# A change to a kernel

A Trainium2 kernel in raw Bass. Each change is traced through the code before it is run; then its result is given, and at the end why.

## The inputs

From the reference program:

~~~python
kernel_name = 'mk_adaln_attn_ffn_d2_seqx_r4_0ed9b6'
~~~

The reference program's inputs, by name, type and shape:

~~~text
x: float32 [4, 512, 512]
fside_BxSxS_0: float32 [4, 512, 512]
cond_512: float32 [4, 128]
L0_cond_w: float32 [512]
L0_cond_u: float32 [512]
L0_attn_Wq: float32 [512, 2048]
L0_attn_Wk: float32 [512, 2048]
L0_attn_Wv: float32 [512, 2048]
L0_attn_Wg: float32 [512, 48]
L0_attn_Wo: float32 [2048, 512]
L0_cond2_w: float32 [512]
L0_cond2_u: float32 [512]
L0_ffn_router_w: float32 [8, 512]
L0_ffn_gate_w: float32 [8, 352, 512]
L0_ffn_up_w: float32 [8, 352, 512]
L0_ffn_down_w: float32 [8, 512, 352]
L1_cond_w: float32 [512]
L1_cond_u: float32 [512]
L1_attn_w_attn: float32 [512, 1536]
L1_attn_b_attn: float32 [1536]
L1_attn_w_proj: float32 [512, 512]
L1_attn_b_proj: float32 [512]
L1_cond2_w: float32 [512]
L1_cond2_u: float32 [512]
L1_ffn_W0: float32 [2048, 512]
L1_ffn_bias0: float32 [2048]
L1_ffn_W1: float32 [512, 2048]
L1_ffn_bias1: float32 [512]
~~~

## The kernel

This version passes the check below. Parts that the changes do not touch are left out, as marked.

~~~python
from contextlib import ExitStack
import numpy as np
import concourse.bass as bass
from concourse import mybir
ALU = mybir.AluOpType
ACT = mybir.ActivationFunctionType
AX = mybir.AxisListType.X
F32 = mybir.dt.float32
F16 = mybir.dt.float16
BF16 = mybir.dt.bfloat16
I32 = mybir.dt.int32
P = 128
B, T, C = 4, 512, 512
CC = C // P
TT = T // P
# ... lines 16 to 27 left out
E, I = 8, 352
# ... lines 29 to 33 left out
WSCALE = 64.0
class Tally:
    def __init__(self, sem, start=0):
        self.sem, self.n, self.base = sem, start, 0
# ... lines 38 to 50 left out
class Core:
    def __init__(self, nc, ctx, dram):
        self.nc, self.ctx, self.d = nc, ctx, dram
    def sem(self, name):
        return self.nc.alloc_semaphore(name=name)
# ... lines 56 to 78 left out
class Wkv:
# ... lines 80 to 116 left out
    def act_prepare(self, act, tile, u, loads):
        act.wait_ge(self.loaded[tile], loads * 16)
        if not isinstance(u, int) or u >= self.raws:
            act.wait_ge(self.s["euk"], u - (self.raws - 1))
        act.activation(self.raw(u)[:], self.kt[tile][:], ACT.Exp).then_inc(self.s["ek_raw"], 1)
    def act_log(self, act, u, slot, b, n, stores):
# ... lines 123 to 125 left out
        act.activation(self.nl[slot][:, 1, :], self.backward_sum(u, 0), ACT.Ln,
                       scale=self.constant("omd", b, n)).then_inc(self.s["ln"], 1)
# ... lines 128 to 213 left out
def guarded_log(dve, out, la, lsig):
    return dve.scalar_tensor_tensor(out=out, in0=la, scalar=LOG_GUARD, in1=lsig, op0=ALU.max, op1=ALU.add)
def conditioned(dve, out, num, fomd, inverse):
    return dve.scalar_tensor_tensor(out=out, in0=num, scalar=fomd, in1=inverse, op0=ALU.mult, op1=ALU.mult)
def wkv_setup(k):
    nc, d, ctx = k.nc, k.d, k.ctx
    UNITS = CC * LAYERS
    names = ("decay", "omd", "beyond", "eu", "cap", "fomd")
    k.wkv = {n: ctx.enter_context(nc.sbuf_tensor("wk_" + n, [P, B, UNITS], F32)) for n in names}
    with ExitStack() as tmp:
# ... lines 224 to 229 left out
        less, inv = sb("less", [P, B, UNITS]), sb("inv", [P, B, UNITS])
# ... lines 231 to 278 left out
def layer0_attn(k):
# ... lines 280 to 283 left out
    with ExitStack() as ctx:
# ... lines 285 to 296 left out
        sg = sb("sg", [P, T])
        yf = sb("yf", [P, T])
        y16 = [sb(f"y16_{i}", [P, 2, CC, T], F16) for i in range(2)]
        of = sb("of", [P, T])
# ... lines 301 to 347 left out
        wkv = Wkv(k, ctx, "wkv0", 2, PER, decays=psd[:, 0:DECAYS],
                  front={"units": CC, "raw": psv, "fwd": banks[:, 0:2, :], "bwd": [psq[0][:], psq[1][:]]})
# ... lines 350 to 398 left out
        with nc.Block() as block:
            @block.sync
            def _(sp):
# ... lines 402 to 404 left out
                def keep(h):
                    sp.dma_start(kept[h], w16[:, h % 2]).then_inc(s[f"w_kept{h % 2}"], 16)
# ... lines 407 to 587 left out
            def _(act):
# ... lines 589 to 606 left out
                def y_log(n):
                    out = front_sg if n < CC else sg[:]
                    act.wait_ge(s["x_loaded"], n * 16 + 16)
                    if n:
                        act.wait_ge(s["yf"], n)
                    act.activation(out, xc[:], ACT.Exp, scale=-1.0).then_inc(s["sig_step"], 1)
                    act.wait_ge(s["sig_step"], n + 1)
                    act.activation(out, out, ACT.Ln, bias=1.0).then_inc(s["sig"], 1)
                def late_log(m):
# ... lines 616 to 622 left out
                    act.activation(y, xc[:] if m < LATE else acc[:, c, :], ACT.Exp,
                                   scale=-1.0).then_inc(s["sig_step"], 1)
                    act.wait_ge(s["sig_step"], n + 1)
                    act.activation(y, y, ACT.Ln, bias=1.0).then_inc(s["sig"], 1)
                def late_invert(m):
                    y = k.yr[:, m // CC, m % CC, :]
                    act.wait_ge(s["lsum"], B * CC + m + 1)
                    act.activation(y, y, ACT.Exp, scale=-1.0).then_inc(s["inv"], 1)
                def y_invert(n):
                    out = front_sg if n < CC else sg[:]
                    act.wait_ge(s["lsum"], n + 1)
                    act.activation(out, out, ACT.Exp, scale=-1.0).then_inc(s["inv"], 1)
                def y_high(b, c):
                    act.wait_ge(s["yf"], b * CC + c + 1)
                    act.activation(y16[b % 2][:, 0, c, :], yf[:], ACT.Copy).then_inc(s["yhi"], 1)
# ... lines 638 to 642 left out
                act.activation(wg[:], wg[:], ACT.Copy, scale=WSCALE).then_inc(s["wg64"], 1)
# ... lines 644 to 661 left out
                def gates(b):
                    act.wait_ge(s["gates_raw"], b + 1)
                    act.activation(gate_raw[:], psv[:, 0:TT * 3 * H0].rearrange("p (t n) -> p t n", t=TT), ACT.Exp,
                                   scale=-1.0 / WSCALE).then_inc(s["gates_step"], 1)
                    act.wait_ge(s["gates_step"], b * 2 + 1)
                    act.activation(gate_raw[:], gate_raw[:], ACT.Ln, bias=1.0).then_inc(s["gates_step"], 1)
                    act.wait_ge(s["gates_step"], b * 2 + 2)
                    act.activation(gate_raw[:], gate_raw[:], ACT.Exp, scale=-1.0).then_inc(s["gates_sig"], 1)
                def exps(g):
                    for bank, tiles in BANK_TILES0:
                        act.wait_ge(s["nmax"], g * 3 + bank + 1)
                        if bank == 2:
                            act.wait_ge(s["cmp_step"], g * CMP_STEPS + 2)
                            act.activation(ec, sc2[:], ACT.Exp).then_inc(s["cmp_e"], 1)
                        for j in tiles:
# ... lines 677 to 679 left out
                            act.activation(window_exp(j), wcols(sw, j), ACT.Exp, bias=nmax[:, 1, j:j + 1],
                                           scale=-1.0, accum_out=sums[:, 2, n:n + 1]).then_inc(s["expd"], 1)
                def take_v(g):
                    act.wait_ge(s["vproj"], g + 1)
                    act.activation(v[:, g % 2].rearrange("p t n -> p (t n)"), psv[:], ACT.Copy,
                                   scale=1.0 / WSCALE).then_inc(s["v_sb"], 1)
# ... lines 686 to 894 left out
            def _(dve):
                def log_sum(n, u):
                    terms = front_sg if n < CC else sg[:]
                    dve.wait_ge(s["sig"], n + 1)
                    dve.wait_ge(wkv.s["ln"], u + 1)
                    guarded_log(dve, terms, wkv.nl[0][:, 1, :], terms).then_inc(s["lsum"], 1)
                def late_sum(m):
                    y = k.yr[:, m // CC, m % CC, :]
                    dve.wait_ge(s["sig"], B * CC + m + 1)
# ... lines 904 to 908 left out
                    guarded_log(dve, y, late_terms(m)[1], y).then_inc(s["lsum"], 1)
                def late_condition(m):
                    b, c = divmod(m, CC)
                    y = k.yr[:, b, c, :]
                    dve.wait_ge(s["inv"], B * CC + m + 1)
# ... lines 914 to 923 left out
                def condition(n):
                    b, c = divmod(n, CC)
                    dve.wait_ge(s["inv"], n + 1)
                    if n:
                        dve.wait_ge(s["ylo"], n)
                    conditioned(dve, yf[:], wkv.nl[0][:, 0, :], wkv.constant("fomd", b, c * LAYERS),
                                front_sg if n < CC else sg[:]).then_inc(s["yf"], 1)
# ... lines 931 to 964 left out
                def softmax(g, between):
# ... lines 966 to 969 left out
                    for bank, tiles in BANK_TILES0:
                        dve.wait_ge(s["scores"], g * 3 + bank + 1)
                        for j in tiles:
                            dve.tensor_reduce(nmax[:, 0, j:j + 1], cols(ps, j), AX, ALU.max, negate=True)
                            i = dve.tensor_tensor_reduce(out=wcols(sw, j), in0=win(ps, j), in1=wcols(wmask, j),
                                                         scale=-1.0, scalar=3.0e38, op0=ALU.add, op1=ALU.min,
# ... lines 976 to 1089 left out
class ExpertWeights:
    def __init__(self, k, ctx):
        self.gate_up = ctx.enter_context(k.nc.sbuf_tensor("gate_up", [P, E, 2, CC, I], F32))
        self.down = ctx.enter_context(k.nc.sbuf_tensor("down", [P, E, KI, C], F32))
        self.loaded = [k.sem(f"expert_loaded{e}") for e in range(E)]
# ... lines 1095 to 1111 left out
def moe_route(k, w):
    nc, d = k.nc, k.d
    with ExitStack() as ctx:
# ... lines 1115 to 1118 left out
        first = sb("first", [P, E])
# ... lines 1120 to 1122 left out
        prior = sb("prior", [P, P])
# ... lines 1124 to 1141 left out
        s = {n: k.sem("mr_" + n) for n in ("const", "rows_ps", "rows", "math", "sums", "exp", "slots", "scattered")}
        with nc.Block() as block:
# ... lines 1144 to 1169 left out
            def _(act):
# ... lines 1171 to 1177 left out
                act.activation(diff[:], diff[:], ACT.Exp).then_inc(s["exp"], 1)
# ... lines 1179 to 1200 left out
            def _(dve):
                dve.wait_ge(s["const"], 8)
                step = Tally(k.sem("mr_step"))
                def then(ins):
                    dve.wait_ge(step.sem, step.inc(ins))
# ... lines 1206 to 1235 left out
def moe_experts(k, w, w1):
    nc, d = k.nc, k.d
    with ExitStack() as ctx:
# ... lines 1239 to 1242 left out
        sg = sb("sg", [P, I])
# ... lines 1244 to 1253 left out
        s = {n: k.sem("me_" + n) for n in (
            "experts", "x0", "x1", "x_ps", "xT", "gate", "up", "sig_step", "sig", "gated", "a", "a_pad", "a_ps", "aT", "down", "y", "stored0",
            "stored1")}
        last = SLOT_TILES - 1
        LAYER = 2
        UNITS = B * CC
        SCANS = 3
        wkv = Wkv(k, ctx, "wkv2", 2, 2, raws=2)
# ... lines 1262 to 1265 left out
        with nc.Block() as block:
# ... lines 1267 to 1353 left out
            def _(act):
# ... lines 1355 to 1357 left out
                def sigmoid(j):
# ... lines 1359 to 1361 left out
                    act.activation(sg[:], psg[:, 0:I], ACT.Exp, scale=-1.0).then_inc(s["sig_step"], 1)
                    act.wait_ge(s["sig_step"], j * 2 + 1)
                    act.activation(sg[:], sg[:], ACT.Ln, bias=1.0).then_inc(s["sig_step"], 1)
                    act.wait_ge(s["sig_step"], j * 2 + 2)
                    act.activation(sg[:], sg[:], ACT.Exp, scale=-1.0).then_inc(s["sig"], 1)
# ... lines 1367 to 1394 left out
            def _(dve):
                dve.memset(a[:], 0.0).then_inc(s["a_pad"], 1)
                dve.wait_ge(s["a_pad"], 1)
                def mul(j):
                    dve.wait_ge(s["sig"], j + 1)
                    dve.tensor_tensor(gs[:], sg[:], psg[:, 0:I], ALU.mult).then_inc(s["gated"], 1)
# ... lines 1401 to 1437 left out
class Layer1Weights:
    KINDS = 3
    def __init__(self, k, ctx):
        self.k = k
        self.w16 = []
        self.s = {n: k.sem("w1_" + n) for n in ("raw", "w64", "whi", "wlo")}
# ... lines 1444 to 1454 left out
    def act_split(self, act, raw, p):
        act.wait_ge(self.s["raw"], p * 16 + 16)
        act.activation(raw[:], raw[:], ACT.Copy, scale=WSCALE).then_inc(self.s["w64"], 1)
# ... lines 1458 to 1472 left out
def layer1_attn(k, w, early):
    nc, d = k.nc, k.d
    with ExitStack() as ctx:
# ... lines 1476 to 1484 left out
        xm = sb("xm", [P, CC, T])
# ... lines 1486 to 1490 left out
        nlc = sb("nlc", [P, 2, T])
        nl0 = sb("nl0", [P, CC, 2, T])
        sg = sb("sg", [P, 2, T])
        yf = sb("yf", [P, T])
        y16 = sb("y16", [P, 2, CC, T], F16)
        ynext = sb("ynext", [P, 2, CC, T], F16)
        qkf = sb("qkf", [P, 2, T])
# ... lines 1498 to 1513 left out
        pso = ctx.enter_context(nc.psum_tensor("ps1_o", [P, 512], F32))
# ... lines 1515 to 1520 stand in the diff
            "bq", "qproj", "q", "q_hi", "kproj", "k", "k_hi", "qk_low", "parts_out", "stacked", "vproj", "vf", "vhi", "vlo", "scores", "nmax", "expd",
            "turned", "thi", "tlo", "pv", "rsum", "o", "ot_ps", "ot_hi", "ot_lo", "proj", "x3", "x3_loaded", "x3_stored")}
        SCALE = float(np.float32(1.0) / np.sqrt(np.float32(D1)))
        PARTS = ((0, 0), (0, 1), (1, 0))
        wkv = Wkv(k, ctx, "wkv3", 1, 1)
# ... lines 1526 to 1528 left out
        UNITS = 2 * CC
# ... lines 1530 to 1537 left out
        def cols(t, j, lo=0, hi=None):
            bank, c0 = score_columns(j)
            hi = P * (j + 1) if hi is None else hi
            return t[bank][:, c0 + lo:c0 + hi] if isinstance(t, list) else t[:, bank, c0 + lo:c0 + hi]
        def chunk_after(b, q, n):
            return (b + (q + n) // CC) % B, (q + n) % CC
        def pieces(q):
            first = EARLY_PIECES + 3 * q
# ... lines 1546 to 1551 stand in the diff
            return pso if co % 2 else psp
        def bank_of(i):
            return ps[1][i % 2] if i < 2 * TT else pso
        def x2_tile(i):
            b, t = divmod(i, TT)
            return (xm if b else x3)[:, :, t * P:(t + 1) * P]
        def y_of(n):
            return y16 if isinstance(n, int) and n < CC else ynext
        with nc.Block() as block:
            @block.sync
            def _(sp):
# ... lines 1563 to 1570 stand in the diff
                    sp.wait_ge(s["x2"], b * TT + TT)
                    sp.dma_start(d["x2"][b].rearrange("c p n -> p c n"), (xm if b else x3)[:]).then_inc(s["x2_stored"], 16)
# ... lines 1573 to 1578 stand in the diff
                    sp.wait_ge(s["x3_stored"], b * 16)
                    sp.dma_start(x3[:], x).then_inc(s["x3_loaded"], 16)
# ... lines 1581 to 1591 left out
                def ff_terms(c):
                    if c == 0:
                        sp.wait_ge(s["x_loaded"], LOADS * 32)
                        sp.wait_ge(s["yf"], (B - 1) * CC + AHEAD)
# ... lines 1596 to 1599 left out
                    sp.dma_start(nlc[:], d["numlog"][3, 0, c]).then_inc(s["f_x"], 16)
                def batch(b, first):
                    for q in range(CC):
# ... lines 1603 to 1607 left out
                        if not final(b):
                            bn, cn = chunk_after(b, q, AHEAD + 1)
                            xg(bn, cn, b * CC + q + (AHEAD + 1))
                        if q == 0 and not first:
                            store(b - 1)
                        if first and q < 2:
                            keep(q + 2)
                            if q == 0:
                                take_x1(3)
# ... lines 1617 to 1621 left out
                            sp.dma_start(y16[:], ynext[:]).then_inc(s["y_here"], 16)
                sp.dma_start(x3[:], d["x1"][0].rearrange("c p n -> p c n")).then_inc(s["x1_first"], 16)
# ... lines 1624 to 1640 stand in the diff
                    batch(b, False)
                batch(B - 1, False)
# ... lines 1643 to 1648 left out
            def _(pool):
                def y_low(c, n):
                    pool.wait_ge(s["yhi"], n + 1)
                    y = y_of(n)
                    pool.tensor_tensor(y[:, 1, c, :], yf_of(n), y[:, 0, c, :], ALU.subtract).then_inc(s["ylo"], 1)
# ... lines 1654 to 1656 left out
                def qk_low(n, kind):
                    pool.wait_ge(s["k_hi" if kind else "q_hi"], n + 1)
                    pool.tensor_tensor(qk16[:, kind, 1], qkf[:, kind], qk16[:, kind, 0],
                                       ALU.subtract).then_inc(s["qk_low"], 1)
                def gather(i):
                    if i >= 2 * TT:
# ... lines 1663 to 1669 stand in the diff
                def low_piece(p):
                    if p < CC * w.KINDS:
                        w.pool_low(pool, raw, p)
                    else:
                        wp_low(p - CC * w.KINDS)
                for i in range(2 * TT):
# ... lines 1676 to 1685 stand in the diff
                def batch(b, first):
                    for q in range(CC):
# ... lines 1688 to 1694 left out
                        if first:
                            low_piece(pieces(q)[0])
                        if first and q == 0:
                            for i in range(3 * TT, 4 * TT):
                                gather(i)
# ... lines 1700 to 1703 left out
                        if first and len(pieces(q)) > 1:
                            low_piece(pieces(q)[1])
# ... lines 1706 to 1714 left out
                        if first and len(pieces(q)) > 2:
                            low_piece(pieces(q)[2])
# ... lines 1717 to 1726 left out
            def _(act):
                def y_log(n, side):
# ... lines 1729 to 1743 stand in the diff
                def take_q(n, q):
                    act.wait_ge(s["qproj"], n + 1)
                    act.activation(qkf[:, 0], psp[:], ACT.Identity, bias=bq[:, q:q + 1],
                                   scale=SCALE / WSCALE).then_inc(s["q"], 1)
                    act.wait_ge(s["q"], n + 1)
                    act.activation(qk16[:, 0, 0], qkf[:, 0], ACT.Copy).then_inc(s["q_hi"], 1)
                def take_k(n, q):
                    act.wait_ge(s["kproj"], n + 1)
                    act.activation(qkf[:, 1], psp[:], ACT.Identity, bias=bqk[:, 1, q:q + 1],
                                   scale=1.0 / WSCALE).then_inc(s["k"], 1)
                    act.wait_ge(s["k"], n + 1)
                    act.activation(qk16[:, 1, 0], qkf[:, 1], ACT.Copy).then_inc(s["k_hi"], 1)
# ... lines 1756 to 1761 left out
                def exps(h, i):
                    for bank, tiles in BANK_TILES:
                        act.wait_ge(s["nmax"], h * 3 + bank + 1)
                        for j in tiles:
                            act.activation(cols(ef[:, i % 2], j), cols(ps[i % 2], j), ACT.Exp,
                                           bias=nmax[:, i % 2, j:j + 1],
                                           accum_out=sums[:, i % 2, j:j + 1]).then_inc(s["expd"], 1)
                def turned_high(h, i):
                    for bank, width in ((0, 512), (1, 512), (2, 256)):
                        act.wait_ge(s["turned"], h * 3 + bank + 1)
                        act.activation(t16[:, i % 2, 0, bank, 0:width], ps[i % 2][bank][:, 0:width],
# ... lines 1773 to 1780 stand in the diff
                    elif p < CC * w.KINDS + CC:
                        c = p - CC * w.KINDS
                        act.wait_ge(w.s["wlo"], CC * w.KINDS)
                        if c:
                            act.wait_ge(s["wp_lo"], c)
                        act.dma_start(wp_raw, d["wp1"][:, c]).then_inc(s["wp_raw"], 16)
                def split_piece(p):
                    if p < CC * w.KINDS:
                        w.act_split(act, raw, p)
                    else:
                        c = p - CC * w.KINDS
                        act.wait_ge(s["wp_raw"], c * 16 + 16)
                        act.activation(wp_raw, wp_raw, ACT.Copy, scale=WSCALE).then_inc(s["wp64"], 1)
                        act.wait_ge(s["wp64"], c + 1)
                        act.activation(wp16[:, 0, c], wp_raw, ACT.Copy).then_inc(s["wp_hi"], 1)
                def ff_log(c):
                    act.wait_ge(s["f_x"], c * 32 + 32)
                    act.activation(sg[:, 0, :], xc[:], ACT.Exp, scale=-1.0).then_inc(s["f_step"], 1)
                    act.wait_ge(s["f_step"], c + 1)
                    act.activation(sg[:, 0, :], sg[:, 0, :], ACT.Ln, bias=1.0).then_inc(s["f_sig"], 1)
                def ff_invert(c):
                    act.wait_ge(s["f_lsum"], c + 1)
                    act.activation(sg[:, 0, :], sg[:, 0, :], ACT.Exp, scale=-1.0).then_inc(s["f_inv"], 1)
# ... lines 1804 to 1807 left out
                def ff_split(c):
                    act.wait_ge(s["f_raw"], c * 16 + 16)
# ... lines 1810 to 1823 stand in the diff
                exps(0, 0)
                y_invert(CC, 0)
                y_high(0, CC)
                def batch(b, first):
                    for q in range(CC):
                        it = b * CC + q
                        for i in range(HPC):
                            h = b * H1 + (q * HPC + i)
# ... lines 1832 to 1845 stand in the diff
                                if more:
                                    take_q(it + 1, (q + 1) % CC)
                            if i == 1:
                                if more:
                                    take_k(it + 1, (q + 1) % CC)
                                if late:
                                    y_log(it + AHEAD, (q + AHEAD) % 2)
                                elif final(b):
                                    ff_log(q)
                                else:
                                    y_invert(it + AHEAD, (q + AHEAD) % 2)
# ... lines 1857 to 1861 left out
                            if i == 2:
                                if q == CC - 1 and more:
                                    act.wait_ge(s["y_here"], b * 16 + 32)
                                if late:
                                    y_invert(it + AHEAD, (q + AHEAD) % 2)
                                elif final(b):
                                    ff_invert(q)
                                else:
                                    y_high((q + AHEAD) % CC, it + AHEAD)
# ... lines 1871 to 1877 left out
                            if i == 3 and late:
                                y_high(AHEAD % CC, AHEAD)
                            if first and i < len(pieces(q)):
                                split_piece(pieces(q)[i])
# ... lines 1882 to 1895 left out
            def _(pe):
                def move(i):
                    pe.wait_ge(s["weighted"], i + 1)
                    if i >= 2 * TT:
                        pe.wait_ge(s["o"], i - 2 * TT)
                    elif i >= 2:
                        pe.wait_ge(s["x2"], i - 1)
                    for c in range(CC):
                        mm = pe.transpose(bank_of(i)[:, c * P:(c + 1) * P], got[:, i % (2 * TT), c * P:(c + 1) * P], k.ident[:])
                    mm.then_inc(s["moved"], 1)
                def project_qk(n, q, kind):
                    if isinstance(n, int) and CC // 2 <= n < CC:
                        pe.wait_ge(w.s["wlo"], n * w.KINDS + kind + 1)
                    for c in range(CC):
                        if isinstance(n, int) and n + kind == 0:
# ... lines 1911 to 1915 left out
                def project_v(n, q):
                    if isinstance(n, int) and CC // 2 <= n < CC:
                        pe.wait_ge(w.s["wlo"], n * w.KINDS + 3)
                    for t in range(TT):
                        for c in range(CC):
                            for m, (yp, wpart) in enumerate(PARTS):
                                mm = pe.matmul(psp[:, t * P:(t + 1) * P], y16[:, yp, c, t * P:(t + 1) * P],
                                               w16[q][:, wpart, 2, c, :], start=c + m == 0,
# ... lines 1924 to 1929 stand in the diff
                        products = [(qk16[0:D1, 0, m], qk16[0:D1, 1, n]) for m, n in PARTS]
# ... lines 1931 to 1936 stand in the diff
                                          start=n == 0, stop=False)
                            mm = pe.matmul(cols(ps[i % 2], j, P * j), k.ident_b[:], k.causal_b[:],
# ... lines 1939 to 1949 left out
                def values(h, q, i):
                    if not (isinstance(h, int) and h == 0):
                        pe.wait_ge(s["o"], h)
                    if isinstance(h, int) and h < 2 * TT:
                        pe.wait_ge(s["x2"], 2 * TT + h + 1)
# ... lines 1955 to 1968 left out
                def output(co, bank=psp):
                    for c in range(CC):
                        for n, (op, wpart) in enumerate(PARTS):
# ... lines 1972 to 1983 stand in the diff
                def batch(b, first):
                    for q in range(CC):
                        it = b * CC + q
                        qn = (q + 1) % CC
                        for i in range(HPC):
# ... lines 1989 to 1991 left out
                            if last_output:
                                pe.wait_ge(s["wp_lo"], CC)
                                pe.wait_ge(s["vf"], it + 2)
# ... lines 1995 to 2001 stand in the diff
                                scores(h + 1, q, i + 1)
# ... lines 2003 to 2008 stand in the diff
                                else:
# ... lines 2010 to 2039 left out
                            if first and h < 2 * TT:
                                move(2 * TT + h)
# ... lines 2042 to 2048 left out
                pe.wait_ge(s["tlo"], B * H1 * 3)
# ... lines 2050 to 2058 left out
            def _(dve):
                def numlog(n):
                    return nl0[:, n] if isinstance(n, int) and n < CC else nlc[:]
                def log_sum(n, side):
# ... lines 2063 to 2074 stand in the diff
                    dve.wait_ge(s["vproj"], n + 1)
                    if not (isinstance(n, int) and n == 0):
# ... lines 2077 to 2087 left out
                def turned_low(h, i):
                    for bank, width in ((0, 512), (1, 512), (2, 256)):
                        dve.wait_ge(s["thi"], h * 3 + bank + 1)
                        dve.tensor_tensor(t16[:, i % 2, 1, bank, 0:width], ps[i % 2][bank][:, 0:width],
                                          t16[:, i % 2, 0, bank, 0:width], ALU.subtract).then_inc(s["tlo"], 1)
                    if not isinstance(h, int) or h >= 2:
# ... lines 2094 to 2105 left out
                def output(b, co, bank=psp):
                    dve.wait_ge(s["proj"], b * CC + co + 1)
                    if co == 0:
                        dve.wait_ge(s["biased"], b * 2 + 2)
# ... lines 2110 to 2116 stand in the diff
                    dve.wait_ge(s["moved"], i + 1)
                    if i % TT == 0:
                        if i < TT:
                            dve.wait_ge(s["x1_first"], 16)
                        else:
                            dve.wait_ge(s["x1_here"], 16 * (i // TT))
                    x = x2_tile(i)
                    dve.tensor_tensor(x, bank_of(i)[:].rearrange("p (c n) -> p c n", c=CC), x, ALU.add).then_inc(s["x2"], 1)
                def add_bias(b, first):
                    if isinstance(b, int):
                        dve.wait_ge(s["x2"], TT)
                        dve.wait_ge(s["x2_stored"], 16)
                    else:
                        dve.wait_ge(s["x3_loaded"], b * 16)
                    for co in range(first, first + 2):
                        i = dve.tensor_scalar(x3[:, co, :], x3[:, co, :], bp[:, co:co + 1], None, ALU.add)
# ... lines 2133 to 2150 stand in the diff
                condition(CC, 0, 1, 0)
                def batch(b, first):
                    for q in range(CC):
                        it = b * CC + q
                        for i in range(HPC):
                            h = b * H1 + (q * HPC + i)
                            last_output = i == 3 and q == 0 and not first
                            if last_output:
# ... lines 2159 to 2171 stand in the diff
                            if last_output:
                                output(b - 1, 2)
# ... lines 2174 to 2176 left out
                            if final(b) and i == 1:
                                dve.wait_ge(s["f_sig"], q + 1)
                                guarded_log(dve, sg[:, 0, :], nlc[:, 1, :], sg[:, 0, :]).then_inc(s["f_lsum"], 1)
                            if final(b) and i == 2:
                                dve.wait_ge(s["f_inv"], q + 1)
                                conditioned(dve, early.y[:, q], nlc[:, 0, :],
                                            wkv.constant("fomd", 0, column(q)), sg[:, 0, :]).then_inc(s["f_y"], 1)
                            if i == late and not final(b):
                                log_sum(it + AHEAD, (q + AHEAD) % 2)
                            if i == 1 + late and not final(b):
                                condition(it + AHEAD, (q + AHEAD) % 2, *chunk_after(b, q, AHEAD))
# ... lines 2188 to 2212 left out
def layer1_ffn(k, w, early):
    nc, d = k.nc, k.d
    with ExitStack() as ctx:
# ... lines 2216 to 2227 left out
        yf = sb("yf", [P, CC, T])
# ... lines 2229 to 2236 left out
        s = {n: k.sem("f_" + n) for n in (
# ... lines 2238 to 2241 left out
        UNITS = (B - FIRST) * CC
        wkv = Wkv(k, ctx, "wkvf", UNITS, 0, raws=UNITS, apart=nl, scans=scans)
# ... lines 2244 to 2253 left out
        with nc.Block() as block:
            @block.sync
            def _(sp):
# ... lines 2257 to 2261 left out
                def load_x(b):
# ... lines 2263 to 2265 left out
                    sp.dma_start(xt[:, b % 2], xsrc).then_inc(s["x_loaded" if b else "x0_loaded"], 16)
                def load_nl(b):
                    if b:
                        sp.wait_ge(s["y"], b * CC)
                    sp.dma_start(nl[:], d["numlog"][3, b].rearrange("c p m n -> p c m n")).then_inc(s["nl_loaded"], 16)
# ... lines 2271 to 2299 left out
            def _(act):
                def high(i):
                    act.wait_ge(s[f"raw{(i - 1) % 3}"], 16 * ((i - 1) // 3 + 1))
                    act.activation(split_piece(i, 0), raw_piece(i), ACT.Copy, scale=WSCALE).then_inc(s["hi"], 1)
                def sigmoid(b):
                    act.wait_ge(s["x_loaded"], b * 16)
                    for c in range(CC):
                        act.activation(yf[:, c, :], xt[:, b % 2, c, :], ACT.Exp, scale=-1.0).then_inc(s["sig_step"], 1)
                    for c in range(CC):
                        act.wait_ge(s["sig_step"], b * CC + c + 1)
                        act.activation(yf[:, c, :], yf[:, c, :], ACT.Ln, bias=1.0).then_inc(s["sig"], 1)
                def invert(b):
                    for c in range(CC):
                        act.wait_ge(s["lsum"], b * CC + c + 1)
                        act.activation(yf[:, c, :], yf[:, c, :], ACT.Exp, scale=-1.0).then_inc(s["inv"], 1)
                def logs(b):
                    for c in range(CC):
                        u = (b - FIRST) * CC + c
                        act.wait_ge(wkv.s["den"], u + 1)
                        act.activation(nl[:, c, 1, :], nl[:, c, 1, :], ACT.Ln,
                                       scale=wkv.constant("omd", *unit(u))).then_inc(wkv.s["ln"], 1)
                def gelu(b, n):
                    act.wait_ge(s["hid"], b * NF + n + 1)
                    act.activation(h[:, n, :], psh[n % 4][:], ACT.Gelu, bias=b0[:, n:n + 1],
                                   scale=1.0 / WSCALE).then_inc(s["gelu"], 1)
                def output(b, co):
# ... lines 2326 to 2328 left out
                    act.activation(e16[:, co % 2, :], pse[co % 2][:], ACT.Identity, bias=b1[:, co:co + 1],
                                   scale=1.0 / WSCALE).then_inc(s["e16"], 1)
# ... lines 2331 to 2396 left out
            def _(dve):
# ... lines 2398 to 2402 left out
                def condition(b):
                    if b:
                        dve.wait_ge(s["hid"], b * NF)
                    if b < FIRST:
                        dve.wait_ge(s["nl_loaded"], b * 16)
                    for c in range(CC):
                        dve.wait_ge(s["sig"], b * CC + c + 1)
                        if b >= FIRST:
                            dve.wait_ge(wkv.s["ln"], (b - FIRST) * CC + c + 1)
                        guarded_log(dve, yf[:, c, :], nl[:, c, 1, :], yf[:, c, :]).then_inc(s["lsum"], 1)
                    for c in range(CC):
                        dve.wait_ge(s["inv"], b * CC + c + 1)
                        if b >= FIRST:
                            dve.wait_ge(wkv.s["num"], (b - FIRST) * CC + c + 1)
                        conditioned(dve, y[:, c, :], nl[:, c, 0, :], wkv.constant("fomd", b, c * LAYERS + LAYER),
                                    yf[:, c, :]).then_inc(s["y"], 1)
# ... lines 2419 to 2447 left out
def rotation():
    half = D0 // 2
    inv = np.float32(1.0) / np.float32(10000.0) ** (np.arange(half, dtype=np.float32) / np.float32(half))
# ... lines 2451 to 2453 left out
    scale = np.float32(D0 ** -0.5)
# ... lines 2455 to 2515 left out
~~~

## The check

Each version is built for the chip and then run in the instruction-level simulator with its race detector on. The run must end, and the outputs must be finite and agree with the reference within bounds. A version can fail by a data race, a semaphore race, a deadlock, NaN or inf, wrong values, a read of memory that it has not written, or a refusal by the build. The simulator fills memory that was never written with NaN and refuses most reads of bytes that still belong to an earlier tile.

## Change 1, to the kernel above

~~~diff
--- before.py
+++ after.py
@@ -1515,6 +1515,7 @@
         psp = ctx.enter_context(nc.psum_tensor("ps1_p", [P, 512], F32))
         first_nl = [k.sem(f"a1_first_nl{c}") for c in range(CC)]
         gathered = [k.sem(f"a1_gathered{b}") for b in range(B)]
+        first_rows = [k.sem(f"a1_first_rows{t}") for t in range(TT)]
         s = {n: k.sem("a1_" + n) for n in (
             "f_raw", "f_64", "f_hi", "f_lo", "f_x", "f_step", "f_sig", "f_lsum", "f_inv", "f_y", "x1_first", "x1_here", "weighted", "moved", "x2", "x2_stored", "wp_raw", "wp64", "wp_hi", "wp_lo",
             "fixed", "biased", "x_loaded", "sig_step", "sig", "lsum", "inv", "yf", "yhi", "ylo", "y_here",
@@ -1546,6 +1547,8 @@
             return range(first, min(first + 3, CC * w.KINDS + CC))
         def yf_of(n):
             return ef[:, 1 - n // 3, n % 3] if isinstance(n, int) and n < CC else yf[:]
+        def sg_of(side):
+            return sg[:, side, :] if side < 2 else qkf[:, side - 2, :]
         def final(b):
             return isinstance(b, int) and b == B - 1
         def out_bank(co):
@@ -1563,8 +1566,7 @@
                 def xg(b, c, n):
                     x = d["x2"][bass.ds(b, 1), c].rearrange("a p n -> (a p) n")
                     nl = d["numlog"][2, bass.ds(b, 1), c].rearrange("a p m n -> (a p) m n")
-                    if not (isinstance(n, int) and n == CC):
-                        sp.wait_ge(s["yf"], n)
+                    sp.wait_ge(s["yf"], n)
                     sp.dma_start(xc[:], x).then_inc(s["x_loaded"], 16)
                     sp.dma_start(nlc[:], nl).then_inc(s["x_loaded"], 16)
                 def keep(b):
@@ -1573,6 +1575,8 @@
                 def take_x1(b):
                     if b >= 2:
                         sp.wait_ge(s["x2_stored"], b * 16)
+                    if b == 2:
+                        sp.wait_ge(s["sig"], CC + 1)
                     sp.dma_start(xm[:], d["x1"][b].rearrange("c p n -> p c n")).then_inc(s["x1_here"], 16)
                 def residual(b):
                     x = d["x2"][bass.ds(b, 1)].rearrange("a c p n -> p (a c) n")
@@ -1624,17 +1628,19 @@
                 for c in range(CC):
                     sp.dma_start(nl0[:, c], d["numlog"][2, 0, c]).then_inc(first_nl[c], 16)
                     if c == 0:
-                        take_x1(1)
+                        for t in range(TT):
+                            sp.wait_ge(first_rows[t], 16)
+                take_x1(1)
                 sp.dma_start(bqk[:], d["bqkv1"]).then_inc(s["fixed"], 16)
                 sp.dma_start(bv[:], d["bv1"].partition_broadcast(P)).then_inc(s["fixed"], 16)
                 sp.dma_start(bp[:], d["bp1"]).then_inc(s["fixed"], 16)
+                for m in range(2):
+                    sp.dma_start(nlc[:, m], d["numlog"][2, 1, 0, :, m]).then_inc(s["x_loaded"], 16)
                 keep(0)
-                keep(1)
-                sp.wait_ge(s["x2_stored"], 32)
-                xg(1, 0, CC)
-                take_x1(2)
                 for kind in range(2):
                     stack(0, 0, kind)
+                keep(1)
+                take_x1(2)
                 xg(1, 1, CC + 1)
                 batch(0, True)
                 with sp.Fori(1, B - 1) as b:
@@ -1663,7 +1669,7 @@
                         pool.wait_ge(s["moved"], i - 2 * TT + 1)
                     pool.indirect_dma_start(got[:, i % (2 * TT), :], None, d["slot_y"],
                                             bass.IndirectOffsetOnAxis(ap=k.slot[:, i:i + 1], axis=0)
-                                            ).then_inc(gathered[i // TT], 16)
+                                            ).then_inc(first_rows[i] if i < TT else gathered[i // TT], 16)
                 def wp_low(c):
                     pool.wait_ge(s["wp_hi"], c + 1)
                     pool.tensor_tensor(wp16[:, 1, c], wp_raw, wp16[:, 0, c], ALU.subtract).then_inc(s["wp_lo"], 1)
@@ -1676,10 +1682,13 @@
                     gather(i)
                 for n in range(CC):
                     y_low(n, n)
-                    gather(2 * TT + n)
                 pool.wait_ge(s["ylo"], CC)
                 pool.sem_inc(s["y_here"], 16)
+                gather(2 * TT)
+                gather(2 * TT + 1)
                 qk_low(0, 0)
+                gather(2 * TT + 2)
+                gather(2 * TT + 3)
                 qk_low(0, 1)
                 v_low(0, 0)
                 y_low(0, CC)
@@ -1729,15 +1738,19 @@
                     if isinstance(n, int) and n < CC:
                         x = x3[:, n, :]
                         act.wait_ge(s["x2"], TT)
+                    elif isinstance(n, int) and n == CC:
+                        x = xm[:, 0, :]
+                        act.wait_ge(s["x2"], 2 * TT)
+                        act.wait_ge(s["x_loaded"], 32)
                     else:
                         x = xc[:]
                         act.wait_ge(s["x_loaded"], n * 32 - 32 * (CC - 1))
-                    act.activation(sg[:, side, :], x, ACT.Exp, scale=-1.0).then_inc(s["sig_step"], 1)
+                    act.activation(sg_of(side), x, ACT.Exp, scale=-1.0).then_inc(s["sig_step"], 1)
                     act.wait_ge(s["sig_step"], n + 1)
-                    act.activation(sg[:, side, :], sg[:, side, :], ACT.Ln, bias=1.0).then_inc(s["sig"], 1)
+                    act.activation(sg_of(side), sg_of(side), ACT.Ln, bias=1.0).then_inc(s["sig"], 1)
                 def y_invert(n, side):
                     act.wait_ge(s["lsum"], n + 1)
-                    act.activation(sg[:, side, :], sg[:, side, :], ACT.Exp, scale=-1.0).then_inc(s["inv"], 1)
+                    act.activation(sg_of(side), sg_of(side), ACT.Exp, scale=-1.0).then_inc(s["inv"], 1)
                 def y_high(c, n):
                     act.wait_ge(s["yf"], n + 1)
                     act.activation(y_of(n)[:, 0, c, :], yf_of(n), ACT.Copy).then_inc(s["yhi"], 1)
@@ -1773,8 +1786,6 @@
                                        ACT.Copy).then_inc(s["thi"], 1)
                 act.preload_act_table_set("natural_log_exp_and_others")
                 wkv.act_load(act, 0, 0, 0, None)
-                y_log(0, 0)
-                wkv.act_prepare(act, 0, 0, 1)
                 def load_piece(p):
                     if p < CC * w.KINDS:
                         w.act_load(act, raw, p)
@@ -1810,14 +1821,19 @@
                     act.activation(wp_raw, wp_raw, ACT.Copy, scale=WSCALE).then_inc(s["f_64"], 1)
                     act.wait_ge(s["f_64"], c + 1)
                     act.activation(early.w0[:, 0, c], wp_raw, ACT.Copy).then_inc(s["f_hi"], 1)
+                y_log(0, 0)
+                y_log(1, 1)
                 for n in range(CC):
-                    if n + 1 < CC:
-                        y_log(n + 1, (n + 1) % 2)
-                    y_invert(n, n % 2)
-                    y_high(n, n)
+                    y_invert(n, n)
+                    if n:
+                        y_high(n - 1, n - 1)
+                    if n + 2 < CC:
+                        y_log(n + 2, n + 2)
+                y_high(CC - 1, CC - 1)
                 load_piece(EARLY_PIECES)
                 act.wait_ge(s["bq"], 1)
                 take_q(0, 0)
+                wkv.act_prepare(act, 0, 0, 1)
                 take_k(0, 0)
                 v_high(0, 0)
                 y_log(CC, 0)
@@ -1832,14 +1848,14 @@
                             late = first and q == 0
                             if final(b) and i == 0:
                                 ff_raw(q)
-                            if first and i and i - 1 < len(pieces(q)):
-                                load_piece(pieces(q)[i - 1] + 1)
                             if i == 1 and (q or not first):
                                 ot_high(it - 1, (q - 1) % CC)
                             more = not final(b) or q + 1 < CC
                             turned_high(h, i)
                             if more or i + 1 < HPC:
                                 exps(h + 1, i + 1)
+                            if first and i and i - 1 < len(pieces(q)):
+                                load_piece(pieces(q)[i - 1] + 1)
                             if i == 0:
                                 if not late and not final(b):
                                     y_log(it + AHEAD, (q + AHEAD) % 2)
@@ -1924,6 +1940,7 @@
                                                stop=c == CC - 1 and m == 2)
                     mm.then_inc(s["vproj"], 1)
                 def scores(h, q, i):
+                    had_bank = not isinstance(h, int) or h >= 2
                     if isinstance(h, int) and h == 0:
                         products = ((qkf[0:D1, 0], qkf[0:D1, 1]),)
                     elif i == 0:
@@ -1931,6 +1948,8 @@
                     else:
                         products = ((stacks[0:SROWS, q % 2, 0, i], stacks[0:SROWS, q % 2, 1, i]),)
                     for bank, tiles in BANK_TILES:
+                        if had_bank:
+                            pe.wait_ge(s["tlo"], h * 3 + (bank - 5))
                         for j in tiles:
                             for n, (a, b) in enumerate(products):
                                 pe.matmul(cols(ps[i % 2], j), a[:, j * P:(j + 1) * P], b[:, 0:P * (j + 1)],
@@ -1972,12 +1991,16 @@
                             mm = pe.matmul(bank[:], wp16[:, wpart, c, co * P:(co + 1) * P], ot16[:, op, c, :],
                                            start=c + n == 0, stop=c == CC - 1 and n == 2)
                     mm.then_inc(s["proj"], 1)
-                for i in range(2 * TT):
+                for i in range(TT):
                     move(i)
                 project_qk(0, 0, 0)
                 pe.wait_ge(s["y_here"], 16)
+                move(TT)
+                move(TT + 1)
                 pe.wait_ge(s["q"], 1)
                 project_qk(0, 0, 1)
+                move(TT + 2)
+                move(TT + 3)
                 pe.wait_ge(s["k"], 1)
                 project_v(0, 0)
                 scores(0, 0, 0)
@@ -1995,7 +2018,6 @@
                                 output(0)
                             if first and h == 0:
                                 pe.wait_ge(s["x2"], 2 * TT)
-                            pe.wait_ge(s["tlo"], h * 3)
                             if i < HPC - 1:
                                 if i == 0:
                                     pe.wait_ge(s["stacked"], (it + 1) * 16 * 6)
@@ -2003,6 +2025,8 @@
                             elif more:
                                 pe.wait_ge(s["qk_low"], (it + 2) * 2)
                                 scores(h + 1, q + 1, 0)
+                            else:
+                                pe.wait_ge(s["tlo"], h * 3)
                             if i == 1 and (q or not first):
                                 if more:
                                     pe.wait_ge(s["q"], it + 2)
@@ -2063,12 +2087,12 @@
                     dve.wait_ge(s["sig"], n + 1)
                     if isinstance(n, int) and n < CC:
                         dve.wait_ge(first_nl[n], 16)
-                    guarded_log(dve, sg[:, side, :], numlog(n)[:, 1, :], sg[:, side, :]).then_inc(s["lsum"], 1)
+                    guarded_log(dve, sg_of(side), numlog(n)[:, 1, :], sg_of(side)).then_inc(s["lsum"], 1)
                 def condition(n, side, b, c):
                     dve.wait_ge(s["inv"], n + 1)
                     if not isinstance(n, int) or n > CC:
                         dve.wait_ge(s["ylo"], n)
-                    conditioned(dve, yf_of(n), numlog(n)[:, 0, :], wkv_at(b, c), sg[:, side, :]).then_inc(s["yf"], 1)
+                    conditioned(dve, yf_of(n), numlog(n)[:, 0, :], wkv_at(b, c), sg_of(side)).then_inc(s["yf"], 1)
                 def wkv_at(b, c):
                     return wkv.constant("fomd", b, c * LAYERS + 2)
                 def take_v(n, q):
@@ -2110,7 +2134,10 @@
                     dve.scalar_tensor_tensor(out=x3[:, co, :], in0=bank[:], scalar=1.0 / WSCALE,
                                              in1=x3[:, co, :], op0=ALU.mult, op1=ALU.add).then_inc(s["x3"], 1)
                 def weigh(i):
-                    dve.wait_ge(gathered[i // TT], 16 * TT)
+                    if i < TT:
+                        dve.wait_ge(first_rows[i], 16)
+                    else:
+                        dve.wait_ge(gathered[i // TT], 16 * TT)
                     dve.tensor_scalar(got[:, i % (2 * TT), :], got[:, i % (2 * TT), :], k.weight[:, i:i + 1], None,
                                       ALU.mult).then_inc(s["weighted"], 1)
                 def add_moved(i):
@@ -2133,18 +2160,19 @@
                     i.then_inc(s["biased"], 1)
                 weigh(0)
                 for i in range(TT):
-                    weigh(i + 1)
+                    if i + 1 < TT:
+                        weigh(i + 1)
                     add_moved(i)
                 log_sum(0, 0)
                 for n in range(CC):
                     if n + 1 < CC:
-                        log_sum(n + 1, (n + 1) % 2)
-                    if TT + n + 1 < 2 * TT:
-                        weigh(TT + n + 1)
-                    add_moved(TT + n)
-                    condition(n, n % 2, 0, n)
+                        log_sum(n + 1, n + 1)
+                    condition(n, n, 0, n)
+                    weigh(TT + n)
                 dve.wait_ge(s["fixed"], 48)
                 dve.tensor_scalar(bq[:], bqk[:, 0, :], SCALE, None, ALU.mult).then_inc(s["bq"], 1)
+                for i in range(TT, 2 * TT):
+                    add_moved(i)
                 take_v(0, 0)
                 log_sum(CC, 0)
                 maxima(0, 0)
@@ -2159,13 +2187,13 @@
                                 output(b - 1, 0)
                             if i == 1 and (q or not first):
                                 ot_low(it - 1, (q - 1) % CC)
+                            if first and 0 < h <= 2 * TT:
+                                add_moved(2 * TT + h - 1)
                             if first and h < 2 * TT:
                                 weigh(2 * TT + h)
                             more = not final(b) or q + 1 < CC
                             if more or i + 1 < HPC:
                                 maxima(h + 1, i + 1)
-                            if first and 0 < h <= 2 * TT:
-                                add_moved(2 * TT + h - 1)
                             if last_output:
                                 output(b - 1, 1)
                             turned_low(h, i)
~~~

### Trace

1. Hunks in order.
 - Semaphores: four `first_rows`.
 - `sg_of`: sides 2 and 3 map to `qkf[:, 0]` and `qkf[:, 1]`.
 - `xg`: always waits `yf`.
 - `take_x1(2)`: also waits `sig` 5.
 - SP prologue: `first_rows` waits, `take_x1(1)` after the `nl0` loads, two `nlc` halves in place of `xg(1, 0, CC)`, stacks before `keep(1)`.
 - Pool: gathers 0..3 signal `first_rows`; gathers 8..11 move past `y_here`.
 - ACT: `y_log(CC)` reads `xm`; four sides; `act_prepare` and `load_piece` later.
 - PE: moves 4..7 interleave with the q/k projections; `tlo` waits become per bank inside `scores`.
 - DVE: `weigh` and `add_moved` reordered in the prologue and in `batch`.

2. Does SP hang on `first_rows[t]`? Each gets 16 from `gather(t)`, issued in the Pool loop `for i in range(2 * TT)`. The wait printed in `gather` is under `if i >= 2 * TT`, so gathers 0..7 do not depend on SP's later work. `weigh(0..3)` wait the same semaphores, one DMA each. `weigh(4..7)` wait `gathered[1]` at 64, fed by gathers 4..7. `gathered[0]` has no printed user left.

3. ACT and DVE, first y units.
 - ACT issues log0, log1, inv0, log2, inv1, high0, log3, inv2, high1, inv3, high2, high3.
 - DVE issues sum0, sum1, cond0, weigh4, sum2, cond1, weigh5, sum3, cond2, weigh6, cond3, weigh7.
 - sum2 needs `sig` 3, from log2, which follows inv0, which needs `lsum` 1 from sum0. sum3 needs `sig` 4, from log3 after high0, which needs `yf` 1 from cond0, already issued. inv3 needs `lsum` 4 from sum3.
 No cycle forms, and the counts rise in unit order.

4. Is `qkf` still in use as a sigmoid when `take_q(0, 0)` overwrites it? cond2 and cond3 are its last readers there. ACT's `y_high(CC - 1, CC - 1)` waits `yf` 4 ahead of `take_q`, and `take_k` comes later still. The first writes to sides 2 and 3 are the Exp of log2 and log3, so nothing unwritten is read. `y_log(CC, 0)` reuses `sg[:, 0]` behind the same `yf` 4.

5. The `nlc` load. `d["numlog"][2, 1, 0, :, m]` is [P, T] by the layout that `xg` rearranges as `a p m n`, matching `nlc[:, m]`. Two DMAs of 16 make 32. The next increments come from `xg(1, 1, CC + 1)`, which waits `yf` 5, so only these two can meet the 32. That matters because the Trainium skill's DMA page warns that overlapping DMAs on one semaphore can fill each other's count. `log_sum(CC)` reads `nlc` after `sig` 5, whose producer waited 32; `condition(CC)` follows. The reload waits `yf` 5, after both reads.

6. Is `xm` complete when `y_log(CC)` reads it? It waits `x2` 8; `add_moved(4..7)` write the four column slices of `xm`. `take_x1(1)` precedes them by `x1_here` 16. The overwrite, `take_x1(2)`, waits `x2_stored` 32, so both `keep` DMAs have landed, and `sig` 5, after the Exp has read `xm`. DVE's `add_moved(8)` waits `x1_here` 32 and so is ordered behind both. `xg(1, 1, ...)` reads DRAM x2 after that same `x2_stored` wait on SP.

7. Can PE, DVE, ACT and Pool lock in the prologue? PE does moves 0..3, `project_qk(0,0,0)`, `y_here`, moves 4 and 5, `q` 1, the k projection, moves 6 and 7, then `k` 1. Move 4 needs `weighted` 5 (weigh4) and `x2` 3, both earlier. `take_q` needs `bq`, which DVE writes after weigh7 and `fixed` 48; SP issues those three DMAs with no wait beyond `first_rows`. DVE then runs `add_moved(4..7)`: move 6 needs `x2` 5 and move 7 needs `x2` 6, from adds 4 and 5, whose moves come earlier. `project_v` needs `k`; `act_prepare` before `take_k` needs only the load issued at ACT's start. `take_v` then meets `vproj`, and ACT's `x2` 8 is already on its way. Pool's gathers 8..11 need `moved` 1..4, done by then. The body of `stack` is not printed; its Pool producers, `qk_low(0, 0)` and `qk_low(0, 1)`, depend on no `keep(1)` or `take_x1(2)`.

8. PSUM in `move`: `ps[1][i % 2]` is reused after `x2` i-1, meaning add i-2 is complete. `scores(0)` writes `ps[0]`; `scores(1)` follows PE's wait of `x2` 8. No reader of `ps[1]` remains.

9. The per-bank `tlo`. Head H reuses the banks of head H-2. Its bank b is released at (H-2)*3 + b + 1 = 3H + b - 5, exactly the new expression. For H=2 the values are 1, 2, 3; H=3 gives 4, 5, 6; H=16 gives 43, 44, 45. Heads 0 and 1 skip it, covered by step 8. The highest value, 3H-3, equals the old `h * 3` with H = h+1, so later instructions lose nothing. The branch with no `scores` keeps the old wait. `turned_low` follows `turned_high` per bank, so `tlo` implies both readers are done.

10. DVE's earlier `add_moved(2 * TT + h - 1)`. At h=1 it needs `moved` 9, from move 8 at the end of PE's trip 0, which needs `weighted` 9 from DVE trip 0. At h=5, add 12 needs `x1_here` 48: SP's `keep(2)` needs `x2` 12, done at h=4. At h=8, add 15 needs move 15 of PE trip 7. The displaced `maxima(h+1)` needs scores issued after that move anyway, so the new order adds no backward edge. The `o` producers are unprinted, but move 7+h asks only for heads up to h-2.

11. `load_piece` after `exps`: is `raw` filled in time? At i=1 the load is still ahead of that trip's `split_piece`, which waits the DMA. Taking `EARLY_PIECES` as 6, which the unwaited first two projections suggest, projection n=2 during q=1 needs pieces 6..8, split during q=0, and n=3 needs 9..11, split during q=1. No `exps` depends on a piece loaded behind it.

12. `act_prepare` moved past `take_q`: its consumer is in the unprinted `batch` lines, since the printed DVE and Pool prologues use no `ek_raw`. The semaphore total also cannot be formed; four are added.

13. Weighing: no printed chain breaks. The riskiest new access is ACT reading `xm[:, 0, :]` before SP reloads it, closed by `sp.wait_ge(s["sig"], CC + 1)`; the sides in `qkf` are closed by `y_high(CC - 1, CC - 1)`. What remains open is unprinted: `stack`, the placement of `raw`, and the semaphore count. The forecast is a pass.

Verdict before the run: it passes the check (chance of passing: 83 in 100).

### Result

The version passed the check. It also gave the right result on a Trainium2 chip.

## Why change 1 passed

A near version failed with a data race:

~~~text
RaceCondition: Single-core race (core 0)
READ(a1_nlc) without proper synchronization with prior op WRITE(a1_nlc) that updates a1_x_loaded to 32, but this READ only waited on a1_x_loaded >= 0 since its last clear or decrement (64 increments before that are not counted). The prior op is SDMA packets on HWDGE queue of SP (qSPDynamicHW) engines 0,1,2,3,4,5,6,7,8,9,10,11,12,13,14,15 (#268 on engine 0).
[cut]
~~~

From that version to this one:

~~~diff
--- before.py
+++ after.py
@@ -1742,4 +1742,5 @@
                         x = xm[:, 0, :]
                         act.wait_ge(s["x2"], 2 * TT)
+                        act.wait_ge(s["x_loaded"], 32)
                     else:
                         x = xc[:]
~~~

The easiest place to break is the first fill of `nlc`. It no longer comes from `xg`, and unit `CC` no longer takes its x from `xc`: `y_log` reads `xm[:, 0, :]`, which `x2` already orders. So nothing about x itself requires a wait on `x_loaded`.

DVE's `log_sum(CC, 0)` waits only `dve.wait_ge(s["sig"], n + 1)` before reading `nlc[:, 1, :]`; its `first_nl` wait is limited to `n < CC`. Its link to the two SP loads is therefore ACT's `act.wait_ge(s["x_loaded"], 32)`, ahead of the Exp and Ln that lead to `sig` 5. `condition(CC, 0, 1, 0)` inherits the order.

The near version lacks exactly that line. Its message names a READ of `a1_nlc` racing the SP DMA that brings `a1_x_loaded` to 32. With 16 per load, that is likely the second load, `nlc[:, 1]`, and the reader likely `log_sum(CC, 0)`; the message names neither by line.

The Trainium skill's DMA page supplies the rule: only the full completion count shows that data has landed. Two loads make 2 × 16 = 32, and the next increments come from `xg(1, 1, CC + 1)`, held behind `yf` 5, so no other load can fill that count.

The trace in hindsight. The forecast was right. Step 5 decided it: it counts 32 and carries that wait through `sig` 5 to `log_sum(CC)`, the order whose loss the near run reports. Recounted: step 9's 3H + b - 5 gives 1, 2, 3 at H = 2 and 43, 44, 45 at H = 16; step 10's add 12 falls at h = 5 with `x1_here` 48.

Step 13 ranks the `xm` reload as riskiest; the near run shows the `nlc` load to be a place that did break. Step 11 takes `EARLY_PIECES` as 6, a guess; steps 7 and 12 lean on the unprinted `stack`, the `act_prepare` consumer and the semaphore total. The pass shows that none of these broke the simulated run, though it does not give the value of `EARLY_PIECES`; the right chip result agrees for the runs made.

To carry over. When a change moves one operand of a unit to another buffer, check whether the wait that came with the old operand also ordered a second buffer for another engine, and trace that buffer's reader back to the full DMA count.
